# Software-pipelined graph-attention layer (eight batches, five engines, raw semaphores): re-timing of the next batch's layer-norm statistics relative to the peeled slots of the batch loop

A Trainium2 kernel in raw Bass, reviewed for correctness before it was run.

## The reference

~~~python
import numpy as np
import jax
import jax.numpy as jnp
def _softmax(x, axis=-1):
    return jax.nn.softmax(x, axis=axis)
def _gelu(x):
    return jax.nn.gelu(x, approximate=True)
def _silu(x):
    return jax.nn.silu(x)
def _sigmoid(x):
    return jax.nn.sigmoid(x)
def _layernorm(x, axis=-1, eps=1e-05):
    m = jnp.mean(x, axis=axis, keepdims=True)
    v = jnp.var(x, axis=axis, keepdims=True)
    return (x - m) / jnp.sqrt(v + eps)
def _scatter_add(tgt, idx, src, axis=0):
    return tgt.at[idx].add(src)
def _segment_sum(src, seg, n):
    return jax.ops.segment_sum(src, seg, n)
kernel_name = 'mk_adj_preln_d1_adj_r2_e0acf6'
def setup_inputs(seed: int=0):
    np.random.seed(seed)
    _w = jnp.asarray
    def _rec_inputs():
        import jax
        import jax.numpy as jnp
        _gk = jax.random.key(seed)
        x = -0.0002928 + 1 * jax.random.normal(jax.random.fold_in(_gk, 1), (8, 1024, 256), jnp.float32)
        _w = (1.0 + jnp.arange(1024, dtype=jnp.float32)) ** (-0.5)
        _w = _w / _w.mean()
        _pij = jnp.clip(0.0078125 * _w[:, None] * _w[None, :], 0.0, 1.0)
        _a = jax.random.uniform(jax.random.fold_in(_gk, 2), (1024, 1024)) < _pij
        _af = _a.astype(jnp.float32)
        adj = _af
        return (x, adj)
    x, adj = _rec_inputs()
    def _L0_gnn_setup():
        import jax, jax.numpy as jnp
        import numpy as np
        B, N, D, H = (4, 1024, 256, 8)
        HD = D // H
        key = jax.random.key(seed)
        ks = jax.random.split(key, 10)
        x = jax.random.normal(ks[0], (B, N, D), dtype=jnp.float32)
        adj = (jax.random.uniform(ks[1], (N, N)) < 0.1).astype(jnp.float32)
        s = 1.0 / np.sqrt(D)
        Wq = jax.random.normal(ks[2], (D, D), dtype=jnp.float32) * s
        Wk = jax.random.normal(ks[3], (D, D), dtype=jnp.float32) * s
        Wv = jax.random.normal(ks[4], (D, D), dtype=jnp.float32) * s
        Wo = jax.random.normal(ks[5], (D, D), dtype=jnp.float32) * s
        bq = jnp.zeros((D,), jnp.float32)
        bk = jnp.zeros((D,), jnp.float32)
        bv = jnp.zeros((D,), jnp.float32)
        bo = jnp.zeros((D,), jnp.float32)
        return {'x': x, 'adj': adj, 'Wq': Wq, 'bq': bq, 'Wk': Wk, 'bk': bk, 'Wv': Wv, 'bv': bv, 'Wo': Wo, 'bo': bo}
    _L0_gnn_all = _L0_gnn_setup()
    _L0_gnn_in = {k: v for k, v in _L0_gnn_all.items() if k in ('Wq', 'bq', 'Wk', 'bk', 'Wv', 'bv', 'Wo', 'bo')}
    del _L0_gnn_all
    return {'x': x, 'adj': adj, 'L0_gnn_Wq': _L0_gnn_in['Wq'], 'L0_gnn_bq': _L0_gnn_in['bq'], 'L0_gnn_Wk': _L0_gnn_in['Wk'], 'L0_gnn_bk': _L0_gnn_in['bk'], 'L0_gnn_Wv': _L0_gnn_in['Wv'], 'L0_gnn_bv': _L0_gnn_in['bv'], 'L0_gnn_Wo': _L0_gnn_in['Wo'], 'L0_gnn_bo': _L0_gnn_in['bo']}
def reference(x, adj, L0_gnn_Wq, L0_gnn_bq, L0_gnn_Wk, L0_gnn_bk, L0_gnn_Wv, L0_gnn_bv, L0_gnn_Wo, L0_gnn_bo):
    import jax
    import jax.numpy as jnp
    def _L0_gnn_ref(x, adj, Wq, bq, Wk, bk, Wv, bv, Wo, bo):
        import jax, jax.numpy as jnp
        import numpy as np
        B, N, D, H = (4, 1024, 256, 8)
        HD = D // H
        b, n, d = x.shape
        q = (x @ Wq + bq).reshape(b, n, H, HD)
        k = (x @ Wk + bk).reshape(b, n, H, HD)
        v = (x @ Wv + bv).reshape(b, n, H, HD)
        scores = jnp.einsum('bqhd,bkhd->bhqk', q, k) / jnp.sqrt(jnp.float32(HD))
        scores = scores + (1.0 - adj)[None, None, :, :] * -1000000000.0
        attn = jax.nn.softmax(scores, axis=-1)
        out = jnp.einsum('bhqk,bkhd->bqhd', attn, v).reshape(b, n, d)
        return out @ Wo + bo
    h = jnp.maximum(_layernorm(x, axis=-1), 0.0)
    x = x + _L0_gnn_ref(h, adj, L0_gnn_Wq, L0_gnn_bq, L0_gnn_Wk, L0_gnn_bk, L0_gnn_Wv, L0_gnn_bv, L0_gnn_Wo, L0_gnn_bo)
    return x
_drawn_inputs = setup_inputs
def setup_inputs(seed=0):
    import zlib
    import numpy as np
    out = dict(_drawn_inputs(seed))
    spreads = {'L0_gnn_bq': (0.0, 0.701),
     'L0_gnn_bk': (0.0, 0.8),
     'L0_gnn_bv': (0.0, 0.1),
     'L0_gnn_bo': (0.0, 0.1)}
    factors = {}
    for name, (base, spread) in spreads.items():
        noise = np.random.default_rng([zlib.crc32(name.encode()), seed]).standard_normal(out[name].shape)
        drawn = base * np.exp(spread * noise) if base else spread * noise
        out[name] = jnp.asarray(drawn.astype(out[name].dtype))
    for name, factor in factors.items():
        out[name] = (out[name] * factor).astype(out[name].dtype)
    return out
~~~

## The kernel before

This version deadlocked:

~~~text
DeadlockException: Deadlock detected!
simulate(): machine quiescent with 38 timeline(s) still parked — deadlock:
  core 0 I-1538: parked on SemWait { wait: SyncWait { sync_type: semaphore, id: 145, ant_name: Some("qk_done"), wait_mode: sem_ge_imm, wait_value: Some(62), wait_reg: None }, receive_overhead_ns: 8 }
  core 0 I-1540: parked on DeviceAcquire { device: Engine { engine: Activation, component: WAIT_STAGE }, role: OTHER, parts: DeviceParts { mask: 65535, mode: 0 } }
  core 0 I-1542: parked on DeviceAcquire { device: Engine { engine: Activation, component: WAIT_STAGE }, role: OTHER, parts: DeviceParts { mask: 65535, mode: 0 } }
  core 0 I-1544: parked on DeviceAcquire { device: Engine { engine: Activation, component: WAIT_STAGE }, role: OTHER, parts: DeviceParts { mask: 65535, mode: 0 } }
  core 0 I-1546: parked on DeviceAcquire { device: Engine { engine: Activation, component: WAIT_STAGE }, role: OTHER, parts: DeviceParts { mask: 65535, mode: 0 } }
  core 0 I-1548: parked on DeviceAcquire { device: Engine { engine: Activation, component: WAIT_STAGE }, role: OTHER, parts: DeviceParts { mask: 65535, mode: 0 } }
  core 0 I-1550: parked on DeviceAcquire { device: Engine { engine: Activation, component: WAIT_STAGE }, role: OTHER, parts: DeviceParts { mask: 65535, mode: 0 } }
  core 0 I-1552: parked on DeviceAcquire { device: Engine { engine: Activation, component: WAIT_STAGE }, role: OTHER, parts: DeviceParts { mask: 65535, mode: 0 } }
[cut]
~~~

~~~python
from contextlib import ExitStack
import concourse.bass as bass
from concourse import mybir
F32 = mybir.dt.float32
F32R = mybir.dt.float32r
ALU = mybir.AluOpType
ACT = mybir.ActivationFunctionType
P = 128
BANK = 512
BATCH, TOKENS, DIM, HEADS = 8, 1024, 256, 8
HEAD_DIM = DIM // HEADS
PARTS = P // HEAD_DIM
PHASES = HEADS // PARTS
TILES = TOKENS // P
DCH = DIM // P
CHUNKS = TOKENS // BANK
UNIT_TILES = 2
UNIT_Q = UNIT_TILES * P
UNIT_ROWS = UNIT_TILES * PARTS
UNITS = TILES // UNIT_TILES
ROWS = UNITS * UNIT_ROWS
BATCH_ROWS = PHASES * ROWS
BATCH_UNITS = PHASES * UNITS
RING = 4
SCORES_AHEAD, MASK_AHEAD, EXP_AHEAD = 4, 3, 1
ACT_COPIES = (4, 7)
EPS = 1e-5
MASKED = 1e9
START_MIN = 3.0e38
QK_STEPS = 2 * CHUNKS
V_STEPS = TILES * P // BANK
HT_STEPS = DCH * CHUNKS
PV_ROW = (0, 3)
INV_ROW, NORM_ROW = 7, 4
PLACES = (1 + UNIT_ROWS, PARTS + UNIT_ROWS)
def place(half, u, r):
    if half == 0:
        return u % 2 if r == 0 else r + 1
    return 2 * r + u % 2 if r < PARTS else PARTS + r
PIECES = 4
STEPS = (
    (("qk", 0, (1, 1, 2, 2)), ("o", 3, (5, 6, 7, 7)), ("qk", 1, (9, 9, 10, 10)), ("qk", 2, (12, 13, 14, 15)),
     ("qk", 3, (17, 17, 18, 18)), ("v", 0, (20, 20, 21, 21)), ("v", 1, (23, 23, 25, 25)),
     ("ht", 0, (27, 27, 27, 27)), ("ht", 1, (28, 28, 28, 28)), ("ht", 2, (29, 29, 29, 29)),
     ("ht", 3, (30, 30, 30, 30))),
    (("qk", 0, (1, 1, 2, 2)), ("v", 0, (4, 4, 5, 5)), ("qk", 1, (6, 6, 7, 7)), ("v", 1, (9, 9, 10, 10)),
     ("o", 0, (13, 14, 15, 15)), ("qk", 2, (17, 17, 18, 18)), ("qk", 3, (20, 21, 22, 22)),
     ("o", 1, (25, 25, 26, 26)), ("o", 2, (29, 29, 30, 30))),
)
START_STEPS = (("ht", 0), ("ht", 1), ("qk", 0), ("ht", 2), ("ht", 3), ("qk", 1), ("qk", 2), ("qk", 3),
               ("v", 0), ("v", 1))
STATS = {8 + t: t for t in range(TILES)}
HEAD = UNIT_ROWS + 2
def steps(g, first, last):
    return [(kind, s, at) for kind, s, at in STEPS[g]
            if not (first and g == 0 and kind == "o")
            and not (last and (kind == "ht" or g == 1 and kind in ("qk", "v")))]
def side_work(g, i, first, last):
    for kind, s, at in steps(g, first, last):
        if i in at:
            return kind, s, [n for n in range(PIECES) if at[n] == i]
    return None, 0, []
def step_before(g, kind, s, first, last):
    here = [(k, n) for k, n, _ in steps(g, first, last)]
    k = here.index((kind, s))
    if k:
        return 0, *here[k - 1]
    if first and g == 0:
        return None
    return 1, *[(k, n) for k, n, _ in steps(1 - g, first and g == 1, last and g == 1)][-1]
def gnn_kernel(nc, x, adj, Wq, bq, Wk, bk, Wv, bv, Wo, bo, out):
    SCALE = float(HEAD_DIM) ** -0.5
    x_v = x.rearrange("b (t p) d -> b p t d", p=P)
    out_v = out.rearrange("b (t p) d -> b p t d", p=P)
    adj_v = adj.rearrange("(t p) k -> p t k", p=P)
    with ExitStack() as ctx:
        def sb(name, shape, dt=F32):
            return ctx.enter_context(nc.sbuf_tensor(name, shape, dt))
        def sb_raw(name, shape):
            at = nc.sbuf_base
            return sb(name, shape), nc.alloc_sbuf_tensor_at(f"{name}_raw", shape, F32R, offset=at)
        def pb(name, shape, dt=F32):
            return ctx.enter_context(nc.psum_tensor(name, shape, dt))
        def sem(name):
            return ctx.enter_context(nc.semaphore(name))
        mask = sb("mask", [P, TILES, TOKENS])
        q_stack = [sb(f"q_stack{g}", [P, PARTS, TOKENS], F32R) for g in range(PHASES)]
        k_stack = [sb(f"k_stack{g}", [P, PARTS, TOKENS], F32R) for g in range(PHASES)]
        rows, rows_raw = sb_raw("rows", [P, RING, TOKENS])
        turned_at = nc.sbuf_base
        turned = [sb(f"turned_{'ab'[half]}", [P, PLACES[half], PARTS, P]) for half in range(2)]
        start_parts = [nc.alloc_sbuf_tensor_at(f"start_{n}", [P, TOKENS], F32R, offset=turned_at + k * TOKENS * 4)
                       for k, n in enumerate(("q_hi", "k_hi", "q_lo", "k_lo"))]
        start_hi, start_lo = start_parts[0:2], start_parts[2:4]
        hi = [sb(f"{n}_hi", [P, BANK], F32R) for n in "qk"]
        lo = [sb(f"{n}_lo", [P, BANK], F32R) for n in "qk"]
        ht = sb("ht", [P, DCH, TOKENS])
        xn, xn_raw = sb_raw("xn", [P, TILES, DIM])
        v = [sb(f"v{g}", [P, TILES, P]) for g in range(PHASES)]
        w = {n: sb(f"w{n}", [P, DCH, DIM]) for n in "qkvo"}
        heads_t = [sb("heads_t0", [P, TOKENS]), sb("heads_t1", [P, 2, UNIT_Q])]
        res = sb("res", [P, 2, UNIT_TILES, DIM])
        ident_r = sb("ident_r", [P, P], F32R)
        bo_row = sb("bo_row", [P, DIM])
        bias = {n: sb(f"b{n}_col", [P, PHASES]) for n in "qkv"}
        row_min = sb("row_min", [P, RING])
        row_sum = sb("row_sum", [P, 2, UNIT_ROWS])
        row_inv = sb("row_inv", [P, UNIT_ROWS])
        inv_wide, inv_wide_raw = sb_raw("inv_wide", [P, UNIT_ROWS, HEAD_DIM])
        inv_t = inv_wide[:].rearrange("p j d -> p (j d)")
        stats = sb("stats", [P, TILES, 6])
        mean_var = sb("mean_var", [P, TILES, 2])
        ln = {n: sb(f"ln_{n}", [P, TILES]) for n in ("neg_mean", "var", "power", "rstd", "t0", "t1", "t2")}
        ps_scores = [pb(f"ps_scores{i}", [P, TOKENS]) for i in range(2)]
        ps_turn = [pb(f"ps_turn{i}", [P, PARTS, P]) for i in range(2)]
        ps_heads = pb("ps_heads", [P, BANK])
        ps_side = pb("ps_side", [P, BANK])
        start_banks = [ps_side[:], ps_heads[:]] + [ps_turn[i][:].rearrange("p k n -> p (k n)") for i in range(2)]
        HT_BANKS, QK_BANKS, V_BANKS = start_banks[0:2], start_banks[2:4], start_banks[0:2]
        BO_BANK = ps_scores[0][:, 0:DIM]
        START = 1
        LN_STEPS = 7
        qk_weights_in = sem("qk_weights_in")
        weights_in = sem("weights_in")
        mask_in = [sem(f"mask_in{i}") for i in range(2)]
        x_start_in = sem("x_start_in")
        x_in = sem("x_in")
        res_in = [sem(f"res_in{i}") for i in range(2)]
        stacked = [[sem(f"stacked{g}_{h}") for h in range(PARTS)] for g in range(PHASES)]
        start_stacked = [sem(f"start_stacked{h}") for h in range(PARTS)]
        out_stored = sem("out_stored")
        weights_ready = sem("weights_ready")
        mask_ready = sem("mask_ready")
        ident_ready = sem("ident_ready")
        bo_done = sem("bo_done")
        bo_ready = sem("bo_ready")
        stats_done = sem("stats_done")
        moments_done = sem("moments_done")
        ln_chain = sem("ln_chain")
        normed = sem("normed")
        scores_done = sem("scores_done")
        masked = sem("masked")
        exp_done = sem("exp_done")
        turn_a = sem("turn_a")
        turn_b = sem("turn_b")
        copied_a = sem("copied_a")
        copied_b = sem("copied_b")
        heads_done = sem("heads_done")
        inv_done = sem("inv_done")
        inv_spread = sem("inv_spread")
        inv_turned = sem("inv_turned")
        inv_copied = sem("inv_copied")
        heads_normed = sem("heads_normed")
        ht_turned = sem("ht_turned")
        ht_done = sem("ht_done")
        qk_done = sem("qk_done")
        hi_done = sem("hi_done")
        lo_done = sem("lo_done")
        v_done = sem("v_done")
        v_ready = sem("v_ready")
        o_done = sem("o_done")
        res_ready = sem("res_ready")
        out_ready = sem("out_ready")
        def row(b, g, i):
            return b * BATCH_ROWS + (g * ROWS + i)
        def unit(b, g, u):
            return b * BATCH_UNITS + (g * UNITS + u)
        def ahead(g, i, k):
            return g * ROWS + i + k
        def qk_step(b, g, s):
            return b * (2 * QK_STEPS) + (g * QK_STEPS + s)
        def v_step(b, g, s):
            return b * (2 * V_STEPS) + (g * V_STEPS + s)
        def next_phase(b, g):
            return (b, 1) if g == 0 else (b + 1, 0)
        def held(eng, count):
            return count if isinstance(count, int) else eng.snap(eng.to_reg(count))
        def slots(eng, slot):
            def rest_of(b, last):
                for g in range(PHASES):
                    for i in range(HEAD if g == 0 else 0, ROWS):
                        slot(b, g, i, False, last)
            for i in range(HEAD):
                slot(0, 0, i, True, False)
            with eng.Fori(0, BATCH - 1) as b:
                rest_of(b, False)
                for i in range(HEAD):
                    slot(b + 1, 0, i, False, False)
            rest_of(BATCH - 1, True)
        POOL_COPIES = 3
        START_DMAS = 2 * PARTS - POOL_COPIES
        STEP_DMAS = PARTS
        def stack_count(g, fills, steps_more=0):
            whole = fills * (QK_STEPS * STEP_DMAS) + steps_more * STEP_DMAS
            return (whole + (START_DMAS - QK_STEPS * STEP_DMAS if g == 0 else 0)) * 16
        def parts_of(n, q_hi, k_hi, q_lo, k_lo):
            return (q_hi, q_lo, q_hi, q_lo) if n == "q" else (k_hi, k_hi, k_lo, k_lo)
        def stack_start(eng, done, h, n, copies):
            dst, parts = {"q": q_stack, "k": k_stack}[n][0], parts_of(n, *start_hi, *start_lo)
            for r in copies:
                eng.dma_start(dst[r * HEAD_DIM:(r + 1) * HEAD_DIM, h, :].bitcast(F32),
                              parts[r][h * HEAD_DIM:(h + 1) * HEAD_DIM, :].bitcast(F32)).then_inc(done, 16)
        def stack_step(eng, g, s):
            n, cols = "qk"[s % 2], slice(s // 2 * BANK, (s // 2 + 1) * BANK)
            dst, parts = {"q": q_stack, "k": k_stack}[n][g], parts_of(n, *hi, *lo)
            for h in range(PARTS):
                for r in range(PARTS):
                    eng.dma_start(dst[r * HEAD_DIM:(r + 1) * HEAD_DIM, h, cols].bitcast(F32),
                                  parts[r][h * HEAD_DIM:(h + 1) * HEAD_DIM, :].bitcast(F32)
                                  ).then_inc(stacked[g][h], 16)
        block = ctx.enter_context(nc.Block())
        @block.sync
        def _(sp):
            def load_x(b):
                sp.dma_start(xn[:], x_v[b]).then_inc(x_in, 16)
            def load_res(b, u):
                sp.dma_start(res[:, u % 2], x_v[b, :, u * UNIT_TILES:(u + 1) * UNIT_TILES, :]
                             ).then_inc(res_in[u % 2], 16)
            def wait(done, count):
                count = held(sp, count)
                sp.wait_ge(lo_done, QK_STEPS)
                sp.wait_ge(done, count)
            def stack(bg, g, s):
                wait(lo_done, qk_step(bg, g, s) + 1)
                stack_step(sp, g, s)
            def store(b, u, more):
                wait(out_ready, b * UNITS + (u + 1))
                sp.dma_start(out_v[b, :, u * UNIT_TILES:(u + 1) * UNIT_TILES, :], res[:, u % 2]
                             ).then_inc(out_stored, 16)
                if more:
                    wait(out_stored, (b * UNITS + (u + 1)) * 16)
                    load_res(*((b, u + 2) if u + 2 < UNITS else (b + 1, u + 2 - UNITS)))
            def load_weights(n, src, done):
                sp.dma_start(w[n][:], src.rearrange("(c p) n -> p c n", p=P)).then_inc(done, 16)
            def load_column(n, src, done):
                sp.dma_start(bias[n][:], src.rearrange("(g p) -> p g", p=P), allow_slow_non_contiguous=True
                             ).then_inc(done, 16)
            sp.dma_start(xn[:, 0:PARTS, :], x_v[0, :, 0:PARTS, :]).then_inc(x_start_in, 16)
            sp.dma_start(xn[:, PARTS:TILES, :], x_v[0, :, PARTS:TILES, :]).then_inc(x_in, 16)
            load_weights("q", Wq, qk_weights_in)
            load_column("q", bq, qk_weights_in)
            load_weights("k", Wk, qk_weights_in)
            load_column("k", bk, qk_weights_in)
            sp.dma_start(mask[:, 0, :], adj_v[:, 0, :]).then_inc(mask_in[0], 16)
            load_weights("v", Wv, weights_in)
            load_column("v", bv, weights_in)
            load_weights("o", Wo, weights_in)
            sp.dma_start(bo_row[:], bo.partition_broadcast(P)).then_inc(weights_in, 16)
            sp.dma_start(mask[:, 1:TILES, :], adj_v[:, 1:TILES, :]).then_inc(mask_in[1], 16)
            load_res(0, 0)
            load_res(0, 1)
            sp.wait_ge(lo_done, QK_STEPS - 1)
            for h in range(PARTS):
                stack_start(sp, stacked[0][h], h, "q", range(POOL_COPIES, PARTS))
            sp.wait_ge(lo_done, QK_STEPS)
            for h in range(PARTS):
                stack_start(sp, stacked[0][h], h, "k", range(PARTS))
            sp.wait_ge(ht_turned, HT_STEPS)
            load_x(1)
            def first_step(b):
                wait(scores_done, row(b, 0, 0) + 1)
                stack(b, 1, 0)
            def body(b, left):
                for s in range(1, QK_STEPS):
                    stack(b, 1, s)
                if left > 1:
                    wait(ht_turned, b * HT_STEPS + 2 * HT_STEPS)
                    load_x(b + 2)
                if left > 0:
                    wait(scores_done, row(b, 1, 0) + 1)
                    stack(b + 1, 0, 0)
                    stack(b + 1, 0, 1)
                store(b, 0, True)
                if left > 0:
                    stack(b + 1, 0, 2)
                    stack(b + 1, 0, 3)
                store(b, 1, True)
                store(b, 2, left > 0)
                if left > 0:
                    first_step(b + 1)
                store(b, 3, left > 0)
            first_step(0)
            with sp.Fori(0, BATCH - 2) as b:
                body(b, 2)
            body(BATCH - 2, 1)
            body(BATCH - 1, 0)
            sp.wait_ge(out_stored, BATCH * UNITS * 16)
        @block.gpsimd
        def _(pool):
            pool.memset(ident_r[:].bitcast(F32), 0.0).then_inc(turn_b, RING)
            pool.wait_ge(turn_b, RING)
            pool.affine_select(out=ident_r[:], in_=ident_r[:], compare_op=ALU.not_equal, fill=1.0, base=0,
                               pattern=[[-1, P]], channel_multiplier=1).then_inc(ident_ready, 1)
            pool.memset(ln["power"][:], -0.5).then_inc(ln_chain, 1)
            def own():
                pool.wait_ge(ident_ready, 1)
            def deviations(base, tiles, moments_count):
                count = held(pool, moments_count)
                own()
                pool.wait_ge(moments_done, count)
                mean, var = mean_var[:, tiles, 0], mean_var[:, tiles, 1]
                neg_mean, var_eps, rstd, t0, t1, t2 = (ln[n][:, tiles] for n in
                                                       ("neg_mean", "var", "rstd", "t0", "t1", "t2"))
                pool.tensor_scalar(neg_mean, mean, -1.0, None, ALU.mult).then_inc(ln_chain, 1)
                pool.tensor_scalar(var_eps, var, EPS, None, ALU.add).then_inc(ln_chain, 1)
                pool.wait_ge(ln_chain, base + 2)
                pool.tensor_tensor(t0, var_eps, ln["power"][:, tiles], ALU.pow).then_inc(ln_chain, 1)
                pool.wait_ge(ln_chain, base + 3)
                pool.tensor_tensor(t1, t0, t0, ALU.mult).then_inc(ln_chain, 1)
                pool.wait_ge(ln_chain, base + 4)
                pool.tensor_tensor(t2, t1, var_eps, ALU.mult).then_inc(ln_chain, 1)
                count = held(pool, base + 5)
                own()
                pool.wait_ge(ln_chain, count)
                pool.tensor_scalar(t1, t2, -0.5, 1.5, ALU.mult, ALU.add).then_inc(ln_chain, 1)
                pool.wait_ge(ln_chain, base + 6)
                pool.tensor_tensor(rstd, t0, t1, ALU.mult).then_inc(ln_chain, 1)
            def norm(b):
                base = b * LN_STEPS + (LN_STEPS + 1)
                deviations(base, slice(0, TILES), b * TILES + TILES)
                count = held(pool, base + LN_STEPS)
                own()
                pool.wait_ge(ln_chain, count)
                for t in range(TILES):
                    pool.tensor_scalar(xn[:, t, :], xn[:, t, :], ln["neg_mean"][:, t:t + 1],
                                       ln["rstd"][:, t:t + 1], ALU.add, ALU.mult).then_inc(normed, 1)
            def add_bias(b, u):
                pool.wait_ge(res_in[u % 2], (b * (UNITS // 2) + (u // 2 + 1)) * 16)
                pool.tensor_tensor(res[:, u % 2], res[:, u % 2],
                                   bo_row[:].unsqueeze(1).to_broadcast([P, UNIT_TILES, DIM]),
                                   ALU.add).then_inc(res_ready, 1)
            deviations(1, slice(0, PARTS), PARTS)
            deviations(1 + LN_STEPS, slice(PARTS, TILES), TILES)
            pool.wait_ge(lo_done, QK_STEPS - 1)
            for h in range(PARTS):
                stack_start(pool, start_stacked[h], h, "q", range(POOL_COPIES))
            pool.wait_ge(bo_ready, 1)
            def spread(b, g, u):
                count = held(pool, unit(b, g, u) + 1)
                own()
                pool.wait_ge(inv_done, count)
                pool.wait_ge(inv_turned, count)
                pool.tensor_copy(inv_wide[:], row_inv[:].unsqueeze(2).to_broadcast([P, UNIT_ROWS, HEAD_DIM])
                                 ).then_inc(inv_spread, 1)
            def unit_work(b, g, u, last):
                spread(b, g, u)
                if (g, u) == (0, 0):
                    add_bias(b, 0)
                elif (g, u) == (0, 1) and not last:
                    norm(b + 1)
                elif (g, u) == (0, 2):
                    add_bias(b, 1)
                elif (g, u) == (1, 2):
                    add_bias(b, 2)
                elif (g, u) == (1, 3):
                    add_bias(b, 3)
            def body(b, skip, last):
                for g in range(PHASES):
                    for u in range(skip if g == 0 else 0, UNITS):
                        unit_work(b, g, u, last)
            unit_work(0, 0, 0, False)
            with pool.Fori(0, BATCH - 1) as b:
                body(b, 1, False)
                unit_work(b + 1, 0, 0, False)
            body(BATCH - 1, 1, True)
        @block.scalar
        def _(act):
            def exp(m, n):
                act.wait_ge(masked, n + 1)
                u, j = m // UNIT_ROWS, m % UNIT_ROWS
                nc.scalar.activation(rows[:, m % RING, :], rows[:, m % RING, :], ACT.Exp,
                                     bias=row_min[:, m % RING:m % RING + 1], scale=-1.0,
                                     accum_out=row_sum[:, u % 2, j:j + 1]).then_inc(exp_done, 1)
            def copy_a(b, g, i):
                act.wait_ge(turn_a, row(b, g, i) + 1)
                nc.scalar.activation(turned[0][:, place(0, i // UNIT_ROWS, i % UNIT_ROWS)], ps_turn[0][:], ACT.Copy
                                     ).then_inc(copied_a, 1)
            def copy_b(b, g, i):
                act.wait_ge(turn_b, row(b, g, i) + (RING + 1))
                nc.scalar.activation(turned[1][:, place(1, i // UNIT_ROWS, i % UNIT_ROWS)], ps_turn[1][:], ACT.Copy
                                     ).then_inc(copied_b, 1)
            def high_part(b, g, s, dst, bank=ps_side[:]):
                act.wait_ge(qk_done, qk_step(b, g, s) + 1)
                nc.scalar.activation(dst, bank, ACT.Identity, bias=bias["qk"[s % 2]][:, g:g + 1]
                                     ).then_inc(hi_done, 1)
            def copy_ht(b, s, bank=ps_side[:]):
                act.wait_ge(ht_turned, b * HT_STEPS + (s + 1))
                c, k = s // DCH, s % DCH
                nc.scalar.activation(ht[:, k, c * BANK:(c + 1) * BANK], bank, ACT.Relu).then_inc(ht_done, 1)
            def copy_inv(k):
                act.wait_ge(inv_turned, k + 1 + START)
                nc.scalar.activation(inv_t, ps_heads[:, UNIT_Q:], ACT.Copy).then_inc(inv_copied, 1)
            act.sem_inc(copied_a, START)
            act.wait_ge(qk_weights_in, 4 * 16)
            nc.scalar.activation(w["q"][:], w["q"][:], ACT.Copy, scale=-SCALE).then_inc(weights_ready, 1)
            nc.scalar.activation(bias["q"][:], bias["q"][:], ACT.Copy, scale=-SCALE).then_inc(weights_ready, 1)
            for kind, s in START_STEPS:
                if kind == "ht":
                    copy_ht(0, s, HT_BANKS[s % 2])
                elif kind == "qk":
                    act.wait_ge(weights_ready, 2)
                    high_part(0, 0, s, start_hi[s % 2][:, s // 2 * BANK:(s // 2 + 1) * BANK], QK_BANKS[s % 2])
            for m in range(EXP_AHEAD):
                exp(m, m)
            def slot(b, g, i, first, last):
                r = i % UNIT_ROWS
                kind, s, pieces = side_work(g, i - 1, first, last)
                done = PIECES - 1 in pieces
                if kind == "ht" and done:
                    copy_ht(b + 1, s)
                if kind == "qk" and done:
                    nb, ng = next_phase(b, g)
                    for h in range(PARTS):
                        if s == 0:
                            act.wait_ge(stacked[g][h], stack_count(g, b + 1))
                        elif s == 2:
                            act.wait_ge(stacked[ng][h], stack_count(ng, nb, 2))
                    high_part(nb, ng, s, hi[s % 2][:])
                if r == 0 and not (first and i == 0):
                    copy_inv(unit(b, g, i // UNIT_ROWS) - 1)
                m = ahead(g, i, EXP_AHEAD)
                if not (last and m >= BATCH_ROWS):
                    exp(m, row(b, 0, m))
                copy_a(b, g, i)
                if r in ACT_COPIES:
                    copy_b(b, g, i)
            slots(act, slot)
            copy_inv(BATCH * BATCH_UNITS - 1)
        @block.vector
        def _(dve):
            def mask_row(m, n, qt):
                count = held(dve, n + 1)
                dve.wait_ge(mask_ready, 2)
                dve.wait_ge(scores_done, count)
                dve.wait_ge(turn_b, count)
                nc.vector.tensor_tensor_reduce(out=rows[:, m % RING, :], in0=ps_scores[m % 2][:],
                                               in1=mask[:, qt, :], scale=1.0, scalar=START_MIN,
                                               op0=ALU.add, op1=ALU.min,
                                               accum_out=row_min[:, m % RING:m % RING + 1]).then_inc(masked, 1)
            def copy_b(b, g, i):
                dve.wait_ge(turn_b, row(b, g, i) + (RING + 1))
                nc.vector.tensor_copy(turned[1][:, place(1, i // UNIT_ROWS, i % UNIT_ROWS)], ps_turn[1][:]
                                      ).then_inc(copied_b, 1)
            def low_part(b, g, s, dst, high, bank=ps_side[:]):
                dve.wait_ge(hi_done, qk_step(b, g, s) + 1)
                nc.vector.scalar_tensor_tensor(out=dst, in0=bank, scalar=bias["qk"[s % 2]][:, g:g + 1],
                                               in1=high.bitcast(F32), op0=ALU.add, op1=ALU.subtract
                                               ).then_inc(lo_done, 1)
            def copy_v(b, g, s, bank=ps_side[:]):
                dve.wait_ge(v_done, v_step(b, g, s) + 1)
                nc.vector.tensor_copy(v[g][:, s * PARTS:(s + 1) * PARTS, :], bank.rearrange("p (t n) -> p t n", n=P)
                                      ).then_inc(v_ready, 1)
            def moments(b, t):
                if isinstance(b, int) and b == 0 and t == 0:
                    dve.wait_ge(x_start_in, 16)
                elif isinstance(b, int) and b == 0 and t == PARTS or t == 0:
                    dve.wait_ge(x_in, (b + 1) * 16)
                nc.vector.bn_stats(stats[:, t, :], xn[:, t, :]).then_inc(stats_done, 1)
                count = held(dve, b * TILES + (t + 1))
                dve.wait_ge(x_in, 16)
                dve.wait_ge(stats_done, count)
                nc.vector.bn_aggr(mean_var[:, t, :], stats[:, t, :]).then_inc(moments_done, 1)
            def invert(b, g, u, first):
                dve.wait_ge(exp_done, row(b, g, u * UNIT_ROWS) + UNIT_ROWS)
                if not first:
                    dve.wait_ge(inv_spread, unit(b, g, u))
                nc.vector.reciprocal(row_inv[:], row_sum[:, u % 2, :]).then_inc(inv_done, 1)
            def norm_heads(k, g, u):
                dve.wait_ge(inv_copied, k + 1)
                dve.wait_ge(heads_done, k + 1)
                dst = heads_t[0][:, u * UNIT_Q:(u + 1) * UNIT_Q] if g == 0 else heads_t[1][:, u % 2, :]
                nc.vector.tensor_tensor(dst, ps_heads[:, 0:UNIT_Q], inv_t, ALU.mult
                                        ).then_inc(heads_normed, 1)
            def finish(count, u):
                dve.wait_ge(o_done, count)
                dve.wait_ge(res_ready, count)
                nc.vector.tensor_tensor(res[:, u % 2], ps_side[:].rearrange("p (t d) -> p t d", d=DIM),
                                        res[:, u % 2], ALU.add).then_inc(out_ready, 1)
            dve.sem_inc(copied_b, START)
            for t in range(TILES):
                moments(0, t)
            for t in range(TILES):
                dve.wait_ge(ln_chain, 1 + (t // PARTS + 1) * LN_STEPS)
                nc.vector.tensor_scalar(xn[:, t, :], xn[:, t, :], ln["neg_mean"][:, t:t + 1],
                                        ln["rstd"][:, t:t + 1], ALU.add, ALU.mult).then_inc(normed, 1)
            dve.wait_ge(mask_in[0], 16)
            nc.vector.tensor_scalar(mask[:, 0, :], mask[:, 0, :], 1.0, -MASKED, ALU.subtract, ALU.mult
                                    ).then_inc(mask_ready, 1)
            dve.wait_ge(weights_ready, 2)
            for s in range(QK_STEPS):
                cols = slice(s // 2 * BANK, (s // 2 + 1) * BANK)
                low_part(0, 0, s, start_lo[s % 2][:, cols], start_hi[s % 2][:, cols], QK_BANKS[s % 2])
            for s in range(V_STEPS):
                copy_v(0, 0, s, V_BANKS[s])
            dve.wait_ge(weights_in, 4 * 16)
            dve.wait_ge(bo_done, 1)
            nc.vector.tensor_tensor(bo_row[:], BO_BANK, bo_row[:], ALU.add).then_inc(bo_ready, 1)
            dve.wait_ge(mask_in[1], 16)
            nc.vector.tensor_scalar(mask[:, 1:TILES, :], mask[:, 1:TILES, :], 1.0, -MASKED, ALU.subtract, ALU.mult
                                    ).then_inc(mask_ready, 1)
            for m in range(MASK_AHEAD):
                mask_row(m, m, 0)
            def slot(b, g, i, first, last):
                u, r = i // UNIT_ROWS, i % UNIT_ROWS
                m = ahead(g, i, MASK_AHEAD)
                if not (last and m >= BATCH_ROWS):
                    mask_row(m, row(b, 0, m), m % ROWS // PARTS)
                kind, s, pieces = side_work(g, i - 1, first, last)
                if PIECES - 1 in pieces:
                    nb, ng = next_phase(b, g)
                    if kind == "qk":
                        low_part(nb, ng, s, lo[s % 2][:], hi[s % 2][:])
                    elif kind == "v":
                        copy_v(nb, ng, s)
                    elif kind == "o":
                        finish(b * UNITS + (0 if g == 0 else s + 1), s)
                if r == INV_ROW:
                    invert(b, g, u, first)
                if r not in ACT_COPIES:
                    copy_b(b, g, i)
                if r == NORM_ROW and not first:
                    norm_heads(unit(b, g, u) - 1, *((g, u - 1) if u else (1 - g, UNITS - 1)))
                if g == 0 and i in STATS and not last:
                    moments(b + 1, STATS[i])
            def tail():
                norm_heads(BATCH * BATCH_UNITS - 1, 1, UNITS - 1)
                finish(BATCH * UNITS, UNITS - 1)
            slots(dve, slot)
            tail()
        @block.tensor
        def _(pe):
            def side_free(b, g, kind, s, first, last):
                before = step_before(g, kind, s, first, last)
                if before is None:
                    pe.wait_ge(v_ready, V_STEPS)
                    return
                back, kind, s = before
                pb_, pg = (b, g) if not back else (b, 0) if g == 1 else (b - 1, 1)
                nb, ng = next_phase(pb_, pg)
                if kind == "qk":
                    pe.wait_ge(lo_done, qk_step(nb, ng, s) + 1)
                elif kind == "v":
                    pe.wait_ge(v_ready, v_step(nb, ng, s) + 1)
                elif kind == "ht":
                    pe.wait_ge(ht_done, (pb_ + 1) * HT_STEPS + (s + 1))
                else:
                    pe.wait_ge(out_ready, pb_ * UNITS + (0 if pg == 0 else s + 1))
            def scores(m, n, wait_free, fills):
                g, i = m // ROWS % PHASES, m % ROWS
                qt, h = i // PARTS, i % PARTS
                if fills is not None:
                    pe.wait_ge(stacked[g][h], stack_count(g, fills))
                    if isinstance(fills, int) and fills == 1 and g == 0:
                        pe.wait_ge(start_stacked[h], POOL_COPIES * 16)
                if wait_free:
                    pe.wait_ge(masked, n - 1)
                for c in range(CHUNKS):
                    mm = nc.tensor.matmul(ps_scores[m % 2][:, c * BANK:(c + 1) * BANK],
                                          q_stack[g][:, h, qt * P:(qt + 1) * P],
                                          k_stack[g][:, h, c * BANK:(c + 1) * BANK], start=True, stop=True)
                mm.then_inc(scores_done, 1)
            def turn(b, g, i, half):
                n = row(b, g, i)
                done, copied = ((turn_a, copied_a), (turn_b, copied_b))[half]
                if half == 0:
                    pe.wait_ge(exp_done, n + 1)
                pe.wait_ge(copied, n + START)
                for k in range(PARTS):
                    kt = half * PARTS + k
                    tr = nc.tensor.transpose(ps_turn[half][:, k, :].bitcast(F32R),
                                             rows_raw[:, i % RING, kt * P:(kt + 1) * P], ident_r[:])
                tr.then_inc(done, 1)
            def qk(g, s, piece, bank=ps_side[:]):
                n, half, k = "qk"[s % 2], piece // DCH, piece % DCH
                cols = slice(half * BANK // 2, (half + 1) * BANK // 2)
                mm = nc.tensor.matmul(bank[:, cols], w[n][:, k, g * P:(g + 1) * P],
                                      ht[:, k, s // 2 * BANK:(s // 2 + 1) * BANK][:, cols],
                                      start=(k == 0), stop=(k == DCH - 1))
                if piece == PIECES - 1:
                    mm.then_inc(qk_done, 1)
            def values(g, s, t, bank=ps_side[:]):
                tok = slice((s * PARTS + t) * P, (s * PARTS + t + 1) * P)
                for k in range(DCH):
                    mm = nc.tensor.matmul(bank[:, t * P:(t + 1) * P], ht[:, k, tok],
                                          w["v"][:, k, g * P:(g + 1) * P], start=(k == 0), stop=(k == DCH - 1))
                if t == PIECES - 1:
                    mm.then_inc(v_done, 1)
            def turn_ht(s, t, bank=ps_side[:]):
                c, k = s // DCH, s % DCH
                tr = nc.tensor.transpose(bank[:, t * P:(t + 1) * P].bitcast(F32R),
                                         xn_raw[:, c * PARTS + t, k * P:(k + 1) * P], ident_r[:])
                if t == PIECES - 1:
                    tr.then_inc(ht_turned, 1)
            def project_out(k, u, piece):
                t, g = piece // PHASES, piece % PHASES
                if piece == 0:
                    pe.wait_ge(heads_normed, k + 1)
                q0 = u * UNIT_Q + t * P
                lhs = (heads_t[0][:, q0:q0 + P], heads_t[1][:, u % 2, t * P:(t + 1) * P])[g]
                mm = nc.tensor.matmul(ps_side[:, t * DIM:(t + 1) * DIM], lhs, w["o"][:, g, :],
                                      start=(g == 0), stop=(g == PHASES - 1))
                if piece == PIECES - 1:
                    mm.then_inc(o_done, 1)
            def turn_inv(b, g, u, first):
                k = unit(b, g, u)
                pe.wait_ge(inv_spread, k + 1)
                if not first:
                    pe.wait_ge(heads_normed, k)
                for t in range(UNIT_TILES):
                    tr = nc.tensor.transpose(ps_heads[:, UNIT_Q + t * P:UNIT_Q + (t + 1) * P].bitcast(F32R),
                                             inv_wide_raw[:, t * PARTS:(t + 1) * PARTS].rearrange("p h d -> p (h d)"),
                                             ident_r[:])
                tr.then_inc(inv_turned, 1)
            def heads(k, parity, g, half):
                pe.wait_ge((copied_a, copied_b)[half], (k + 1) * UNIT_ROWS + START)
                if half == 0:
                    pe.wait_ge(inv_copied, k + 1)
                for kt in range(PARTS):
                    for h in range(PARTS):
                        p0, p1 = place(half, parity, h), place(half, parity, PARTS + h)
                        mm = nc.tensor.matmul(ps_heads[h * HEAD_DIM:(h + 1) * HEAD_DIM, 0:UNIT_Q]
                                              .rearrange("p (t n) -> p t n", n=P),
                                              v[g][:, half * PARTS + kt, h * HEAD_DIM:(h + 1) * HEAD_DIM],
                                              turned[half][:, p0:p1 + 1:p1 - p0, kt, :],
                                              start=(half == 0 and kt == 0), stop=(half == 1 and kt == PARTS - 1))
                if half == 1:
                    mm.then_inc(heads_done, 1)
            pe.sem_inc(inv_turned, START)
            pe.wait_ge(ident_ready, 1)
            for kind, s in START_STEPS:
                for piece in range(PIECES):
                    if kind == "ht":
                        if s % DCH == 0:
                            pe.wait_ge(normed, s // DCH * PARTS + piece + 1)
                        turn_ht(s, piece, HT_BANKS[s % 2])
                    elif kind == "qk":
                        if piece == 0:
                            pe.wait_ge(weights_ready, 1)
                            pe.wait_ge(ht_done, (s // DCH + 1) * DCH)
                            if s >= 2:
                                pe.wait_ge(lo_done, s - 1)
                        qk(0, s, piece, QK_BANKS[s % 2])
                    else:
                        if piece == 0:
                            pe.wait_ge(weights_in, 4 * 16)
                        values(0, s, piece, V_BANKS[s])
            for g in range(PHASES):
                mm = nc.tensor.matmul(BO_BANK, bias["v"][:, g:g + 1].to_broadcast([P, P]), w["o"][:, g, :],
                                      start=(g == 0), stop=(g == PHASES - 1))
            mm.then_inc(bo_done, 1)
            pe.wait_ge(lo_done, QK_STEPS)
            pe.wait_ge(bo_ready, 1)
            for m in range(SCORES_AHEAD):
                scores(m, m, m >= 2, 1)
            def slot(b, g, i, first, last):
                u, r = i // UNIT_ROWS, i % UNIT_ROWS
                turn(b, g, i, 0)
                turn(b, g, i, 1)
                m = ahead(g, i, SCORES_AHEAD)
                if not (last and m >= BATCH_ROWS):
                    fills = b + (1 if m < BATCH_ROWS else 2) if m % ROWS < PARTS else None
                    scores(m, row(b, 0, m), True, fills)
                if r in PV_ROW and not (first and i < UNIT_ROWS):
                    heads(unit(b, g, u) - 1, u + 1, g if u else 1 - g, PV_ROW.index(r))
                kind, s, pieces = side_work(g, i, first, last)
                if 0 in pieces:
                    side_free(b, g, kind, s, first, last)
                    if kind == "ht" and s % DCH == 0:
                        pe.wait_ge(normed, (b + 1) * TILES + (s // DCH + 1) * PARTS)
                for piece in pieces:
                    if kind == "qk":
                        qk(1 - g, s, piece)
                    elif kind == "v":
                        values(1 - g, s, piece)
                    elif kind == "ht":
                        turn_ht(s, piece)
                    else:
                        project_out(unit(b, 0, 0) - 1 if g == 0 else unit(b, 1, s), s, piece)
                if r == INV_ROW:
                    turn_inv(b, g, u, first)
            def tail():
                k = BATCH * BATCH_UNITS - 1
                for half in range(2):
                    heads(k, 1, 1, half)
                pe.wait_ge(out_ready, BATCH * UNITS - 1)
                for piece in range(PIECES):
                    project_out(k, UNITS - 1, piece)
            slots(pe, slot)
            tail()
_INS = ["x", "adj", "L0_gnn_Wq", "L0_gnn_bq", "L0_gnn_Wk", "L0_gnn_bk", "L0_gnn_Wv", "L0_gnn_bv",
        "L0_gnn_Wo", "L0_gnn_bo"]
def kernel(**inputs):
    import numpy as _np
    import concourse.bacc as _bacc
    from concourse.bass_utils import run_bass_kernel_spmd as _run
    nc = _bacc.Bacc("TRN2", target_bir_lowering=False, num_devices=1)
    arrays, args = {}, []
    for name in _INS:
        a = _np.ascontiguousarray(inputs[name])
        arrays[f"in_{name}"] = a
        args.append(nc.dram_tensor(f"in_{name}", a.shape, mybir.dt.from_np(a.dtype), kind="ExternalInput").ap())
    args.append(nc.dram_tensor("out_0", (BATCH, TOKENS, DIM), F32, kind="ExternalOutput").ap())
    gnn_kernel(nc, *args)
    r = _run(nc, [arrays], core_ids=[0])
    return r.results[0]["out_0"]
~~~

## The change

The kernel runs pre-layer-norm masked attention with a residual as one stream of slots per engine, 64 rows per batch. The first `HEAD` slots of each batch are peeled so that the loop body covers the rest of batch b and the head of batch b+1. The change defines the slots of the next batch's `bn_stats`/`bn_aggr` from `HEAD`, so that all eight lie in the part of a batch that knows whether it is the last. Pool then normalises the next batch's `xn`, and PE transposes it near the end of phase 0, as before.

~~~diff
--- before.py
+++ after.py
@@ -48,10 +48,10 @@
      ("o", 1, (25, 25, 26, 26)), ("o", 2, (29, 29, 30, 30))),
 )
 START_STEPS = (("ht", 0), ("ht", 1), ("qk", 0), ("ht", 2), ("ht", 3), ("qk", 1), ("qk", 2), ("qk", 3),
                ("v", 0), ("v", 1))
-STATS = {8 + t: t for t in range(TILES)}
 HEAD = UNIT_ROWS + 2
+STATS = {HEAD + t: t for t in range(TILES)}
 def steps(g, first, last):
     return [(kind, s, at) for kind, s, at in STEPS[g]
             if not (first and g == 0 and kind == "o")
             and not (last and (kind == "ht" or g == 1 and kind in ("qk", "v")))]
~~~

## The check

The check is the build for the chip, then a run in the instruction-level simulator with its race detector on. The run must end, and the outputs must be finite and agree with the reference within bounds. The ways it can end:

A. it passes
B. a data race: two accesses to the same memory (SBUF, PSUM or DRAM) that nothing orders, a PSUM bank conflict among them
C. a semaphore race: a wait that different increments can meet, or an increment or clear that is not ordered with a wait and can change what the wait sees
D. deadlock or hang: instructions wait on each other for ever, whether the build finds the cycle, the simulator stops, or the run times out
E. NaN or inf turns up in an output or on the way
F. wrong values: finite, but they differ from the reference by more than the check allows
G. a read of memory that was never written or still holds another tile's data, or an access out of bounds
H. the build refuses the kernel: no space, an operand or instruction that the hardware rules do not allow, or a check of the builder such as low-precision accumulation
I. the chip stops the program with an error

## The review, before the run

**The old stop.** `HEAD` is 8 + 2 = 10. The loop's second half calls `slot(b + 1, 0, i, False, False)` for i < 10, so batch 7's head runs with `last=False`. With statistics at slots 8 and 9, DVE called `moments(8, 0)` and waited for `x_in` ≥ 144. Only eight loads count on `x_in`, which gives 128.

The log agrees. DVE stuck at slot 8 of batch 7 leaves `copy_b` of row 9 undone, PE stops in slot 10 before the last pieces of `("qk", 1, (9, 9, 10, 10))`, and ACT waits for `qk_done` 62, which is step (7, 1, 1).

**The new slots.** Keys 10..17 all fall in `rest_of`, where `last` is right. `moments(b + 1, ·)` runs for b = 0..6 and is skipped for 7. `x_in` ≥ (b+2)*16 is met by `load_x(b+1)`, which SP issues in the prologue or in `body(b-1)`.

**Pool against the later slots.** `norm(b + 1)` follows `spread(b,0,1)` (inverse at slot 15) and waits for `moments_done` (b+2)*8, reached at slot 17. PE needs `normed` at slot 27, and the next `spread` only for slot 23. DVE needs nothing from that `norm` up to slot 17, so there is no cycle.

**`xn`, `mean_var`.** Pool writes `xn` in place after `moments_done`. SP reloads after `ht_turned` ≥ (b+2)*4. Pool's old reads of `mean_var` precede `normed`, PE's `ht`, and so the next writes by DVE.

**Why `HEAD` must be 10.** `("o", 3, (5, 6, 7, 7))` is finished in slot 8, and `qk 1` calls `side_free` in slot 9. Both need `first=True` in batch 0.

**Ring and turns.** `turn_b` starts at 4, so `mask_row` n waits for the turn of row n-4. `copied_b` is raised by DVE and ACT, but turn n waits for n + `START`, so one copy at most is outstanding.

**`turned`.** Half 0 is read at PE slot r=0 and half 1 at r=3. The new unit writes the other parity until then, and later copies wait for a later turn. `start_parts` overlay `turned[0]`; PE waits for 80 on each `stacked[0][h]` and 48 on each `start_stacked[h]` before the first turn.

**PSUM.** Four score banks, two turn banks, `ps_heads` and `ps_side` make eight. In `ps_heads` the chain is `turn_inv` → `copy_inv` → `heads` → `norm_heads` → `heads_normed` ≥ k, one engine at a time. This meets the bank-by-quadrant rule of the Trainium skill, "PSUM — Partial Sum Buffer". In `ps_side` every step waits for the reader of `step_before`.

**Stacks.** One fill is 16 DMAs per head. ACT waits for two steps before rewriting `hi[0]`, and step 2 cannot be issued before that wait, so no other increment can meet it. Refills wait for the first score of the other phase.

**Drain.** `inv_turned` reaches 65, `copied_a` 513, `res_in[1]` 256, `out_ready` 32 and `out_stored` 512, each equal to its last wait.

**Least trusted place.** The last batch drops the `ht` steps, so PE waits for the last `v_ready` only at `("o", 0)` in slot (7,1,13), while `heads` reads `v[1]` from slot (7,1,8). The copy is DVE slot (7,0,26). PE's score in slot (7,0,28) waits for `masked` of row 30, which DVE raises in slot 27 after that copy. In-order completion on DVE closes it; `spread` against `norm_heads` relies on the same order in every unit.

**Numerics.** Scores are negated through `-SCALE`, the minimum is subtracted, and empty rows round to 1e9 and become uniform as in the reference. The `hi`/`lo` stacks cover all four products. `bv @ Wo` enters through `bo_row`, which holds because attention weights sum to one.

**Build.** No shape, buffer or instruction kind changes, and the previous version built and ran into batch 7.

A 0.88, B 0.03, C 0.02, D 0.03, E 0.005, F 0.02, G 0.005, H 0.005, I 0.005

Forecast: A

## The result

The version passed the check. It also gave the right result on a Trainium2 chip.

## Why

**What the earlier stop shows.** The log of the stopped run fixes the position of one engine. The only Activation wait it prints is on `qk_done` for 62. That value is `qk_step(7, 1, 1) + 1`, or 7·8 + 4 + 1 + 1, so ACT stood in slot 11 of batch 7, phase 0.

The log is cut, so the other engines have to be counted out. With `STATS = {8 + t: t ...}`, keys 8 and 9 fell inside the ten peeled slots. `slot(b + 1, 0, i, False, False)` runs these for batches 1 to 7, always with `last` false.

In slot 8 of batch 7, DVE therefore called `moments(8, 0)`, which waits for `x_in` at (8 + 1)·16 = 144. Eight loads raise `x_in`: one in the prologue, `load_x(1)`, and six `load_x(b + 2)`. They give 128, and no instruction exists that could add more.

The rest follows in code order. DVE's `copy_b` of row 9 lies in slot 9, behind that wait. PE's second `turn` in slot 10 needs it through `copied_b`. The last pieces of `("qk", 1, (9, 9, 10, 10))` lie behind that turn, and ACT's slot 11 waits for them.

**Why the new keys hold.** Keys are now 10 to 17. All lie in `rest_of`, whose `last` is false for batches 0 to 6 and true for 7, so `not last` skips the statistics of a ninth batch. The other entries that `last` removes, such as the `ht` steps at 27 to 30, were already past the head.

**Early limit.** One key at `HEAD - 1` would put a `moments` call back in the head; with tile 0 there, the wait for 144 returns (not run). Shrinking `HEAD` to 8 instead would keep the old keys 8 to 15 but lose `first` in slots 8 and 9 of batch 0. DVE would call `finish` with count 0, which passes at once, and raise a false `out_ready`; PE's `side_free` in slot 9 would wait for `out_ready` at 0 instead of `lo_done` (not run).

**Late limit.** Pool runs `spread(b, 0, 1)`, then `norm(b + 1)`, then `spread(b, 0, 2)`. `norm` waits for `moments_done`, which is complete at DVE slot 17. PE's `turn_inv` ends slot 23 and needs the second spread.

If tile 7 were moved to slot 24, DVE's `copy_b` there would need PE's slot-24 turn. That turn comes after the slot-23 `turn_inv`, which waits for Pool, which waits in `norm` for that very slot of DVE. This would be a cycle (not run). The change stays six slots short of slot 23.

**Reuse of `xn` and `mean_var`.** SP reloads `xn` only after a wait on `ht_turned`: `sp.wait_ge(ht_turned, HT_STEPS)` for batch 1 and `wait(ht_turned, b * HT_STEPS + 2 * HT_STEPS)` for batch b+2. PE's `ht` turns wait for `normed`, which is raised after Pool has read `mean_var` (by Pool, or for batch 0 by DVE behind `ln_chain`). So DVE's `x_in` wait at tile 0 also orders its next writes of `mean_var`.

**`v[1]` in batch 7.** Without `ht` steps, PE's direct wait on the last `v_ready` comes only at phase-1 slot 13, after `heads` reads `v[1]` in slot 8. The order comes from DVE: `copy_v` is in phase-0 slot 26, and the `masked` count that PE's score in slot 28 needs is raised in slot 27.

**What is not settled.** The passing run and the chip run confirm the whole, not each link. DVE's own parked wait is not printed. Which of the orderings carry little slack in time is not measured.

## On a chip

The Trainium skill's page "VectorE: DVE Perf Modes" reports stale reads on trn2 when a Vector instruction reads what the one before it wrote with no wait between, and `moments` guards its pair with `stats_done`. Here a chip run is reported and was right; it covers the timings of that run only.

## The review in hindsight

The forecast was right. The deciding step was counting `x_in`: "Only eight loads count on `x_in`, which gives 128", against a wait for 144, followed by "Keys 10..17 all fall in `rest_of`, where `last` is right". Between the two it tied the count to the printed `qk_done` 62, which fits this fault; that no second one lay behind it was shown by the passing run.

It also asked what the later slots could break and placed Pool's `norm` between its two spreads. It stopped at "there is no cycle" without giving the limit: by code order the cycle appears with a key at slot 24 (not run). It also did not list the other uses of `last` to show that none falls in the head. Both are gaps in completeness and change nothing here.

## What to carry to other kernels

When the first slots of an iteration are peeled into the previous trip, list every action there that depends on "is this the last one", because the peeled copy may carry the wrong flag. Count the increments a semaphore can ever receive against the largest wait in the final trip. When work is moved later to fix this, check the other side too: follow its consumer in code order and find the first slot at which the producer itself waits for something behind that consumer.
